# A change to a kernel

A Trainium2 kernel in raw Bass. Each change is traced through the code before it is run; then its result is given, and at the end why.

## The inputs

From the reference program:

~~~python
kernel_name = 'mk_hybrid_d1_jaxref_r8_85aea2'
~~~

The reference program's inputs, by name, type and shape:

~~~text
L0_attn_a_x: float32 [1, 2048, 256]
L0_attn_a_Wq: float32 [256, 256]
L0_attn_a_Wk: float32 [256, 256]
L0_attn_a_Wv: float32 [256, 256]
L0_attn_a_Wo: float32 [256, 256]
L0_attn_a_bo: float32 [256]
L0_attn_b_wq_w: float32 [256, 256]
L0_attn_b_wq_b: float32 [256]
L0_attn_b_wk_w: float32 [256, 256]
L0_attn_b_wk_b: float32 [256]
L0_attn_b_wkl_w: float32 [256, 64]
L0_attn_b_wkl_b: float32 [64]
L0_attn_b_wv_w: float32 [256, 256]
L0_attn_b_wv_b: float32 [256]
L0_attn_b_wvl_w: float32 [256, 64]
L0_attn_b_wvl_b: float32 [64]
L0_attn_b_upk_w: float32 [16, 64, 16]
L0_attn_b_upk_b: float32 [16, 16]
L0_attn_b_upv_w: float32 [16, 64, 16]
L0_attn_b_upv_b: float32 [16, 16]
L0_attn_b_wo_w: float32 [256, 256]
L0_attn_b_wo_b: float32 [256]
L0_ffn_gate_w: float32 [64, 256]
L0_ffn_gu_w: float32 [64, 128, 256]
L0_ffn_dp_w: float32 [64, 256, 64]
L0_ffn_sh_gate_w: float32 [64, 256]
L0_ffn_sh_up_w: float32 [64, 256]
L0_ffn_sh_down_w: float32 [256, 64]
L0_ffn_sh_gate1_w: float32 [1, 256]
~~~

## The kernel

This version passes the check below. Parts that the changes do not touch are left out, as marked.

~~~python
from contextlib import ExitStack
import numpy as np
import concourse.bass as bass
from concourse import mybir
F32 = mybir.dt.float32
F32R = mybir.dt.float32r
BF16 = mybir.dt.bfloat16
F16 = mybir.dt.float16
I32 = mybir.dt.int32
U32 = mybir.dt.uint32
ALU = mybir.AluOpType
ACT = mybir.ActivationFunctionType
AX = mybir.AxisListType
P = 128
S = 2048
E = 256
T = S // P
KC = E // P
QB = 512
# ... lines 20 to 27 left out
Q_PLACES, K_PLACES = (slice(0, 2), slice(2, 3)), (slice(0, 3, 2), slice(1, 2))
TERMS = 3
HALF = P // 2
ROW_BIAS = TERMS * D
ROW_MAX = [ROW_BIAS + 2, ROW_BIAS]
GH = 4
G = H // GH
UP, DOWN = list(range(NB)), list(range(NB))[::-1]
BLOCKS = [(g, b) for g in range(G) for b in (UP if g < G - 1 else DOWN)]
NP = 3
FILL = 256
# ... lines 39 to 41 left out
NEXP = 64
EI = 64
TOPK = 8
GC = NEXP + 2
EW = KC * 2 * EI + E // 2
HT = T // 2
HALVES = [range(HT, T), range(HT)]
SLOTS = HT * P * TOPK
# ... lines 50 to 55 stand in the diff
NRING, NOUT, NBUF, NFETCH = 5, 2, 2, 3
GATHERS = 4 * NG
EQ = TOPK // 2
SIDE = 2
PIECES = HT * TOPK // EQ
W_SPLITS = [0, 9, 18, 27, 36, 47, 58, NEXP]
EARLY = 4
# ... lines 63 to 69 stand in the diff
for _name in W_COLS:
    W_OFF[_name] = NWB
# ... lines 72 to 86 left out
    full = [(hh, [(p, r, c)]) for r in range(TPB) for c in range(b) for p in range(2) for hh in range(2)]
    diagonal = [(hh, [(0, 1, b), (1, 1, b)]) for hh in range(2)]
# ... lines 89 to 97 left out
def core_plan():
# ... lines 99 to 110 left out
    sums = [("pv", g, b, j, e) for e, (g, b, j) in enumerate(units)]
# ... lines 112 to 133 left out
        bank = max_bank_free[uses % NMAX]
# ... lines 135 to 152 left out
        if (item[4], 1) not in exps:
# ... lines 154 to 166 left out
    while any(at[k] < len(s) for k, s in enumerate(streams)):
# ... lines 168 to 177 left out
        item = streams[k][at[k]]
# ... lines 179 to 240 left out
        elif kind == "pv":
            _, g, b, j, e = item
# ... lines 243 to 250 left out
    return plan
def down_set(n):
# ... lines 253 to 261 stand in the diff
    pairs = range(PAIRS)
    map_steps = [("columns", 1)] + [(part, i) for i in range(HT) for part in ("low", "high")]
    map_steps += [("index_out", 1), ("places", 1), ("table_out", 1)]
# ... lines 265 to 267 left out
    streams = [("pool", [("gather", m) for m in range(GATHERS)]),
               ("pe", [("index", i) for i in range(HT)] + [("table", 1)]),
               ("pe", [("turn", m) for m in range(2 * NG)]),
               ("pe", [("down", n) for n in pairs]),
               ("pe", [("gate_up", n) for n in pairs]),
# ... lines 273 to 281 stand in the diff
    free = dict(FIRST)
    done = {}
    def needs(kind, n):
        if kind == "gather":
            if NG <= n < 2 * NG:
# ... lines 287 to 292 left out
        elif kind == "turn":
            yield "gather", n, LAND
            if n >= NBUF:
                yield "store", n - NBUF, 0.0
        elif kind == "index":
            yield "high", n, 0.0
        elif kind == "table":
# ... lines 300 to 309 stand in the diff
            yield "gate", n, 0.0
            if n == SINGLE + 1 - SINGLE % 2:
                yield "table_out", 1, 0.0
            elif n:
                yield "out", down_before(n), 0.0
        elif kind == "silu":
            yield "gate_up", n, 0.0
            if n >= 2:
                yield "gate", n - 2, 0.0
        elif kind == "out":
            yield "down", n, 0.0
            if n >= NOUT:
                yield "out", n - NOUT, STORED
# ... lines 323 to 333 stand in the diff
            yield "turn", n, 0.0
            if n >= NG:
                yield "gate_up", n // 2, BEHIND
# ... lines 337 to 359 left out
    while True:
        best = None
        for k, (engine, items) in enumerate(streams):
            if at[k] < len(items):
                when = ready(items[at[k]])
                if when is not None:
                    when = max(when, free[engine])
                    if best is None or when < best[0]:
                        best = (when, k)
        if best is None:
            break
        when, k = best
# ... lines 372 to 379 stand in the diff
def build(nc, A, parts="afbf"):
    plan = core_plan()
    tensor_plan, scalar_plan, vector_plan = expert_plan()
    ctx = ExitStack()
    with ctx:
        def sem(name):
            return ctx.enter_context(nc.semaphore(name))
        def tile(name, shape, dt=F32, stack=ctx):
            return stack.enter_context(nc.sbuf_tensor(f"{name}_t", shape, dt))
# ... lines 389 to 396 left out
        ident = tile("ident", [P, P])
        ones = tile("ones", [P, 1])
# ... lines 399 to 404 stand in the diff
        cut16 = tile("cut16", [P, 2, P], BF16)
        bias_cols = tile("bias_cols", [P, 10])
# ... lines 407 to 421 left out
        row_keys = [tile("row_keys0", [P, HT, NEXP], F32, routing)]
# ... lines 423 to 445 left out
        fill = tile("fill", [S // FILL, FILL], F32R, pre)
# ... lines 447 to 462 left out
        sums = tile("sums", [P, 2, QB], F32, core)
# ... lines 464 to 467 left out
        weights = tile("weights", [P, NEXP * EW], F32, moe)
        temps = ExitStack()
        tile("tokens_head", [P, TEMPS_FROM * P], F32, temps)
        logits = tile("logits", [P, T, GC], F32, temps)
        chosen = tile("chosen", [P, T, NEXP], F32, temps)
        mask16 = tile("mask16", [P, T, NEXP], F16, temps)
        col_keys = tile("col_keys", [P, HT, NEXP], F32, temps)
        top = tile("top", [P, T, TOPK], F32, temps)
        tally = tile("tally", [NEXP, P], F32, temps)
        full = tile("full", [NEXP, TOPK], F32, temps)
        gate1 = tile("gate1", [P, T], F32, temps)
        gate1_inv = tile("gate1_inv", [P, T], F32, temps)
        blocks_col = tile("blocks_col", [NEXP, 1], F32, temps)
        block_rows = tile("block_rows", [NEXP, P], F32, temps)
        spare = tile("spare", [NEXP, P], F32, temps)
        ones32 = tile("ones32", [P, P], F32, temps)
        ones16 = tile("ones16", [P, P], F16, temps)
# ... lines 485 to 491 stand in the diff
        col_split = tile("col_split", [P, 2, HT, TOPK], F16, temps)
# ... lines 493 to 499 stand in the diff
        outs = tile("outs", [P, NOUT, 2, E], F32, moe)
        silu = tile("silu", [P, 2, PW], F32, moe)
        inter = tile("inter", [P, 2, PW], F32, moe)
        fetched = tile("fetched", [P, NFETCH, 2, EW], F32, moe)
# ... lines 504 to 508 left out
        table = [silu[EI + 32 * h:EI + 32 * h + 1, 0, :].bitcast(I32) for h in range(2)]
        index = [tile(f"index{h}", [P, NG], U32, moe) for h in range(2)]
        ring = tile("ring", [P, NRING, E], F32, moe)
        row_top = tile("row_top", [P, T, TOPK], F32, moe)
        rows_of = tile("rows_of", [P, T, TOPK], U32, moe)
# ... lines 514 to 517 left out
        q_rows = nc.dram_tensor("q_rows", [E, TERMS, S], F32).ap()
        k_rows = nc.dram_tensor("k_rows", [E, TERMS, S], F32).ap()
# ... lines 520 to 564 left out
        consts_set = sem("consts_set")
        map_set = sem("map_set")
        weights_in = [sem(f"weights_in{c}") for c in range(len(W_SPLITS) - 1)]
# ... lines 568 to 573 left out
        mask_done = sem("mask_done")
        soft_step = sem("soft_step")
        route_exp = sem("route_exp")
# ... lines 577 to 582 stand in the diff
        hot_step = sem("hot_step")
        hot_done = sem("hot_done")
        bounds_ready = sem("bounds_ready")
        indexed = sem("indexed")
        index_ready = sem("index_ready")
        place_step = sem("place_step")
        placed = sem("placed")
        table_ready = sem("table_ready")
        row_done = sem("row_done")
        rows_ready = sem("rows_ready")
# ... lines 593 to 597 left out
        tile_stored = sem("tile_stored")
        gate_up_done = sem("gate_up_done")
        silu_done = sem("silu_done")
        fetch_done = sem("fetch_done")
        gated = sem("gated")
        down_done = sem("down_done")
# ... lines 604 to 608 left out
        shared_down = sem("shared_down")
        shared_scaled = sem("shared_scaled")
        shared_added = sem("shared_added")
        fetch_other = sem("fetch_other")
# ... lines 613 to 659 left out
        for item in plan:
# ... lines 661 to 666 left out
        for item in plan:
            if item[0] in ("max", "turn", "ctx", "turn_ctx", "project"):
                mu_of[item] = len(mu_of)
        MU = len(mu_of)
        PV = len(e_of) // 2
        def cut_no(layer, g, b, j):
            return (layer * len(BLOCKS) + BLOCKS.index((g, b))) * TPB + j - TPB * b
# ... lines 674 to 679 stand in the diff
            return BANK[4 + m % NBUF][:, 0:E]
# ... lines 681 to 684 left out
        def down_banks(n):
# ... lines 686 to 693 stand in the diff
            return f * len(range(slot, GATHERS, NRING))
        def turned(t, part, order=UP):
            return lambda i: t[:, part, i % KC, order[i // KC] * QB:(order[i // KC] + 1) * QB]
        LAT_OF = {"VL": slice(0, DL), "KL": slice(DL, 2 * DL)}
# ... lines 698 to 841 left out
        def inverse_std(pool, n, place):
            if n < len(phases):
                b = order_of[phases[n]][place]
                tiles = slice(b * TPB, (b + 1) * TPB)
                pool.wait_ge(aggr_done, n * T + (place + 1) * TPB)
                pool.tensor_scalar(var_eps[:, tiles], mean_var[:, tiles, 1], EPS, None, ALU.add).then_inc(eps_done, 1)
                pool.wait_ge(eps_done, n * NB + place + 1)
                pool.tensor_tensor(rstd[:, tiles], var_eps[:, tiles], minus_half[:, :].broadcast_to([P, TPB]), ALU.pow)\
                    .then_inc(rstd_done, 1)
        def experts_pool(pool, f):
            pool.wait_ge(pv_done, (f + 1) * PV)
# ... lines 853 to 869 stand in the diff
                pool.wait_ge(shared_scaled, 2 * (at + 1))
                tokens = x[:, 2 * n:2 * n + 2, :]
                pool.tensor_tensor(tokens, tokens, outs[:, n % 2, :, :], ALU.add).then_inc(shared_added, 1)
            for n in range(NSHARED):
                at = f * NSHARED + n
                pool.wait_ge(shared_up, 4 * (at + 1))
                if n >= 2:
                    pool.wait_ge(shared_down, at - 1)
# ... lines 878 to 910 left out
        def _(pool):
# ... lines 912 to 914 left out
            pool.affine_select(out=ident[:, :], in_=ident[:, :], compare_op=ALU.not_equal, fill=1.0, base=0,
                               pattern=[[-1, P]], channel_multiplier=1).then_inc(ident_ready, 1)
            pool.affine_select(out=cut[:, :], in_=cut[:, :], compare_op=ALU.is_ge, fill=NEG, base=0,
                               pattern=[[-1, P]], channel_multiplier=1).then_inc(ident_ready, 1)
# ... lines 919 to 921 left out
            pool.memset(fill[:, :].bitcast(F32), 1.0).then_inc(fill_ready, 1)
            pool.iota(steps[:, :], [[P, TOPK]], base=0, channel_multiplier=0, allow_small_or_imprecise_dtypes=True)\
                .then_inc(consts_set, 1)
            pool.wait_ge(consts_set, 1)
# ... lines 926 to 933 stand in the diff
                if opening:
# ... lines 935 to 992 left out
        def experts_act(act, f, keep_turned):
# ... lines 994 to 1009 left out
            for n in range(NSHARED):
# ... lines 1011 to 1014 left out
                for side in range(2):
                    rows = slice(side * EI, (side + 1) * EI)
                    act.activation(ring[rows, n % 2, :], BANK[n % 2][EI:P, 0:PW], ACT.Copy).then_inc(shared_up, 1)
# ... lines 1018 to 1020 left out
            shared_scale(NSHARED - 1)
            for h in range(2):
# ... lines 1023 to 1048 stand in the diff
                    if n == TEMPS_FROM:
                        act.wait_ge(index_ready, 2 * f + 2)
                        act.wait_ge(table_ready, 2 * f + 2)
                    if h == 1:
                        act.wait_ge(gate_up_done, f * PAIRS + (at + NG) // 2 + 1)
                    act.activation(tokensT[:, 0:KC * SLOTS].rearrange("p (k s) -> p k s", k=KC)[:, :, at * P:(at + 1) * P],
                                   turn_bank(n).rearrange("p (k c) -> p k c", k=KC),
                                   ACT.Copy).then_inc(tile_stored, 1)
# ... lines 1057 to 1153 left out
                    experts_act(act, n, keep_turned)
        def experts_pe(pe, f, turn, router):
# ... lines 1156 to 1162 stand in the diff
                    pe.wait_ge(shared_in, 16 * (f + 1))
                    pe.wait_ge(logits_out, NB * (f + 1))
# ... lines 1165 to 1181 left out
            def tallies(h):
                misc = map_banks(h)[2]
                pe.wait_ge(mask_done, 2 * f + h + 1)
                tiles = HALVES[h]
# ... lines 1186 to 1188 left out
            def counts(h):
                tiles = HALVES[h]
                if h == 1:
                    pe.wait_ge(shared_up, 4 * NSHARED * (f + 1))
                    pe.wait_ge(shared_scaled, 2 * NSHARED * (f + 1))
                for bank in map_banks(h)[0:2]:
                    by_tile = bank.rearrange("p (t e) -> p t e", t=HT)
                    pe.matmul(by_tile, earlier16[:, :], mask16[:, tiles.start:tiles.stop, :], start=True, stop=False,
# ... lines 1197 to 1213 stand in the diff
                pe.wait_ge(hot_done, 2 * (g + 1))
                for k in range(TOPK):
                    last = pe.matmul(out, hot[i % 2][:, k // SIDE, 0:P, k % SIDE], hot[i % 2][:, k // SIDE, P:P + NEXP, k % SIDE],
                                     start=first and k == 0, stop=final and k == TOPK - 1, skip_group_check=True)
                last.then_inc(indexed, 1)
            def table_row(h, out):
                pe.wait_ge(place_step, 8 * (2 * f + h + 1))
# ... lines 1221 to 1228 left out
            shared_gate_up(2)
            shared_out(1)
# ... lines 1231 to 1237 stand in the diff
                    shared_gate_up(i + 4)
# ... lines 1239 to 1245 stand in the diff
                elif kind == "table":
                    table_row(1, BANK[3])
                elif kind == "turn":
                    slot = n % NRING
                    if n == 0:
                        pe.wait_ge(keys_done, 4 * f + 2)
# ... lines 1252 to 1258 left out
                elif kind == "gate_up":
                    if n >= NBUF:
                        pe.wait_ge(gated, 2 * (f * PAIRS + n - NBUF + 1))
                    bank = gate_up_bank(n)
                    h, j = half_of(n)
                    if n == 0:
                        pe.wait_ge(index_ready, 2 * f + 1)
                        pe.wait_ge(bounds_ready, f + 1)
# ... lines 1267 to 1285 stand in the diff
                elif kind == "down":
                    pe.wait_ge(gated, 2 * (f * PAIRS + n + 1))
                    if n == 0:
                        pe.wait_ge(keys_done, 4 * (f + 1))
                        pe.wait_ge(bounds_ready, f + 1)
                    if n == SINGLE + 1 - SINGLE % 2:
                        pe.wait_ge(index_ready, 2 * f + 2)
                        pe.wait_ge(table_ready, 2 * f + 2)
                    elif n:
                        pe.wait_ge(out_ready, f * PAIRS + down_before(n) + 1)
                    for blk in range(2):
# ... lines 1297 to 1303 stand in the diff
        def _(pe):
            def bank_of(u):
# ... lines 1306 to 1314 left out
            def turn(phase, place, u, source):
# ... lines 1316 to 1510 left out
        def experts_dve(dve, f, statistics, normalise, projection):
# ... lines 1512 to 1520 left out
            def masks(h):
                tiles = slice(HALVES[h].start, HALVES[h].stop)
# ... lines 1523 to 1527 left out
                dve.tensor_tensor(mask16[:, tiles, :], chosen[:, tiles, :], logits[:, tiles, 0:NEXP], ALU.not_equal)\
                    .then_inc(mask_done, 1)
            def exponents():
                dve.wait_ge(top_done, HT * (2 * f + 2))
                for h in range(2):
                    tiles = slice(HALVES[h].start, HALVES[h].stop)
# ... lines 1534 to 1564 stand in the diff
                dve.tensor_single_scalar(col_int[:, 2, :], col_int[:, 0, :], P - 1, op=ALU.bitwise_and).then_inc(col_step, 1)
                dve.wait_ge(col_step, step + 2)
                dve.tensor_copy(col_split[:, 0, :, :].rearrange("p t k -> p (t k)"), col_int[:, 1, :]).then_inc(col_step, 1)
                dve.wait_ge(col_step, step + 3)
                dve.tensor_copy(col_split[:, 1, :, :].rearrange("p t k -> p (t k)"), col_int[:, 2, :]).then_inc(col_step, 1)
                dve.wait_ge(col_step, step + 5)
# ... lines 1571 to 1588 left out
            def block_table(h, sums):
                step = 8 * (2 * f + h)
                dve.tensor_scalar(past[:, 0, :], sums[:, 0:NEXP], row_starts[:, 0:1], None, ALU.is_le).then_inc(place_step, 1)
                dve.wait_ge(place_step, step + 1)
                dve.tensor_reduce(places[:, 0:1], past[:, 0, :], AX.X, ALU.add).then_inc(place_step, 1)
                dve.tensor_tensor(past[:, 1, :], sums[:, NEXP:2 * NEXP], past[:, 0, :], ALU.mult).then_inc(place_step, 1)
                dve.wait_ge(place_step, step + 3)
                dve.tensor_reduce(places[:, 1:2], past[:, 1, :], AX.X, ALU.add).then_inc(place_step, 1)
# ... lines 1597 to 1621 stand in the diff
                dve.wait_ge(soft_step, 9 * f + 1)
                dve.reciprocal(gate1_inv[:, :], gate1[:, :]).then_inc(soft_step, 1)
            def shares():
                dve.wait_ge(route_exp, 3 * f + 3)
                for h in range(2):
                    tiles = slice(HALVES[h].start, HALVES[h].stop)
                    dve.tensor_tensor(route[h][:, :, :], route[h][:, :, :], mask16[:, tiles, :], ALU.mult).then_inc(soft_step, 1)
                for h in range(2):
                    tiles = slice(HALVES[h].start, HALVES[h].stop)
# ... lines 1631 to 1640 left out
            masks(0)
            logits_of(2)
# ... lines 1643 to 1650 stand in the diff
            exponents()
            column_keys(0)
            columns(0)
            for i in range(HT):
                low_hots(0, i)
                high_hots(0, i)
# ... lines 1657 to 1669 stand in the diff
                at, half = first // TOPK, slice(first % TOPK, first % TOPK + EQ)
                t = HALVES[h][at]
                step = STEPS * f + 3 * i + h
                if i:
                    dve.wait_ge(weight_step, step)
# ... lines 1675 to 1682 left out
                if i % PIECES == PIECES - 1:
                    tiles = slice(HALVES[h].start, HALVES[h].stop)
# ... lines 1685 to 1691 left out
            for kind, n in vector_plan:
# ... lines 1693 to 1701 left out
                elif kind == "places":
                    dve.wait_ge(bounds_ready, f + 1)
                    block_table(1, bounds)
                elif kind == "table_out":
                    table_out(1, BANK[3])
                elif kind == "rows":
                    rows(n)
                elif kind == "shares":
# ... lines 1710 to 1727 stand in the diff
                    if n >= 2:
                        dve.wait_ge(down_done, at - 1)
                    elif n == 0:
                        dve.wait_ge(shared_down, NSHARED * (f + 1))
# ... lines 1732 to 1951 left out
    gate_up = np.concatenate([f["gu_w"], np.concatenate([f["sh_gate_w"], f["sh_up_w"]], 0)[None]], 0)
    gate_up = gate_up.reshape(NEXP + 1, P, KC, P).transpose(3, 0, 2, 1).reshape(P, NEXP + 1, KC * P)
    down = np.concatenate([f["dp_w"], f["sh_down_w"][None]], 0)
    down = down.reshape(NEXP + 1, 2, P, EI).transpose(1, 3, 0, 2).reshape(P, NEXP + 1, P)
    experts = np.concatenate([gate_up, down], 2).reshape(P, (NEXP + 1) * EW)
# ... lines 1957 to 1973 left out
~~~

## The check

Each version is built for the chip and then run in the instruction-level simulator with its race detector on. The run must end, and the outputs must be finite and agree with the reference within bounds. A version can fail by a data race, a semaphore race, a deadlock, NaN or inf, wrong values, a read of memory that it has not written, or a refusal by the build. The simulator fills memory that was never written with NaN and refuses most reads of bytes that still belong to an earlier tile. The race detector takes semaphore waits and drains, with what follows from them, as order. Queue order serves between TensorE's matmuls and transposes, except in the row-tile case below; on another engine it does not order a compute instruction's write after an earlier compute instruction's read, whatever the distance. It also counts as data races, when nothing orders them, two engines on one PSUM bank and 32-partition quadrant, reads included; two matmuls from different row tiles of one tiling mode into one bank and quadrant; and two Pool instructions in which different Q7 cores both read or both write the same 16 partitions, the cores being counted from each operand's start partition. A wait on an engine's compute instruction covers its earlier compute instructions. Most reads of SBUF or PSUM bytes last written under another tensor's name are refused, padding included.

## Change 1, to the kernel above

~~~diff
--- before.py
+++ after.py
@@ -50,6 +50,9 @@
 NG = SLOTS // P
 NBLK = 2 * NG
 NPAIR = NBLK // 2
+FIXED = NEXP // 2
+MARK = 32768.0
+MAP_SETS = 13
 NSHARED = T // 2
 PAIRS = 2 * NPAIR
 PW = 2 * P
@@ -63,7 +66,6 @@
 TEMPS_FROM = 32
 LAST_LOAD = 24
 SINGLE = 20
-OTHER_FROM = NPAIR // 2
 W_COLS = {"q": E, "k": E, "v": E, "kl": 2 * DL, "vl": DL, "upk": E, "upv": E}
 W_CHUNKS = {"q": KC, "k": KC, "v": KC, "kl": KC, "vl": KC, "upk": 1, "upv": 1}
 W_OFF, NWB = {}, 0
@@ -253,9 +255,15 @@
     return 0 if n < SINGLE else n % NBUF
 def down_before(n):
     return max(k for k in range(n) if down_set(k) == down_set(n))
+def own_weights(n):
+    return n % NPAIR < FIXED
+def loose_no(n):
+    return n // NPAIR * (NPAIR - FIXED) + n % NPAIR - FIXED
+def loose_pair(v):
+    return v // (NPAIR - FIXED) * NPAIR + FIXED + v % (NPAIR - FIXED)
 def expert_plan():
     LAND, STORED, LOADED, SIGNAL, BEHIND = 2.4, 3.2, 6.0, 0.15, 2.5
-    COST = {"gather": 1.27, "turn": 0.35, "gate_up": 0.8, "down": 0.5, "index": 0.65, "table": 0.6, "fetch": 1.15,
+    COST = {"gather": 1.27, "turn": 0.35, "gate_up": 0.8, "down": 0.5, "index": 0.65, "table": 0.6, "fetch": 0.58,
             "store": 0.4, "silu": 0.4, "out": 0.61, "gate": 0.88, "other": 0.6, "columns": 3.4, "low": 0.75, "high": 0.95, "index_out": 0.3,
             "places": 2.2, "table_out": 0.5, "rows": 2.2, "shares": 4.0, "weights": 1.4, "combine": 0.5}
     FIRST = {"pool": 0.0, "pe": 10.0, "act": 4.5, "dve": 13.0}
@@ -273,9 +281,9 @@
                ("act", [("store", m) for m in range(2 * NG)]),
                ("act", [("silu", n) for n in pairs]),
                ("act", [("out", n) for n in pairs]),
-               ("act", [("fetch", n) for n in pairs]),
+               ("act", [("fetch", n) for n in pairs if not own_weights(n)]),
                ("dve", [("gate", n) for n in pairs]),
-               ("dve", [("other", n) for n in pairs if n >= OTHER_FROM]),
+               ("dve", [("other", n) for n in pairs if not own_weights(n)]),
                ("dve", [("combine", n) for n in range(2 * NG)]),
                ("dve", map_steps),
                ("dve", pieces)]
@@ -300,10 +308,15 @@
             yield "places", 1, 0.0
         elif kind == "gate_up":
             h, j = n // NPAIR, n % NPAIR
-            yield "fetch", n, 0.0
-            if n >= OTHER_FROM:
+            if not own_weights(n):
+                yield "fetch", n, 0.0
                 yield "other", n, 0.0
-            yield "store", h * NG + min(2 * j + 2, NG - 1), 0.0
+            elif h == 0 and 2 * j + 1 >= W_SPLITS[-2]:
+                yield "weights", PIECES - 1, LOADED
+                yield "out", LAST_LOAD, LOADED
+            if j == 0 and h == 1:
+                yield "table_out", 1, 0.0
+            yield "store", h * NG + min(2 * j + 1, NG - 1), 0.0
             if n >= NBUF:
                 yield "gate", n - NBUF, 0.0
         elif kind == "down":
@@ -323,11 +336,9 @@
             if n >= LAST_LOAD + NOUT:
                 yield "weights", PIECES - 1, STORED
         elif kind in ("fetch", "other"):
-            if n >= NFETCH:
-                yield "down", n - NFETCH, 0.0
-            if 2 * n + 1 >= W_SPLITS[-2]:
-                yield "weights", PIECES - 1, LOADED
-                yield "out", LAST_LOAD, LOADED
+            v = loose_no(n)
+            if v >= NFETCH:
+                yield "down", loose_pair(v - NFETCH), 0.0
             if n >= NPAIR:
                 yield "table_out", 1, 0.0
         elif kind == "store":
@@ -372,8 +383,7 @@
         engine, items = streams[k]
         item = items[at[k]]
         at[k] += 1
-        halved = 0.5 if item[0] == "fetch" and item[1] >= OTHER_FROM else 1.0
-        free[engine] = done[item] = when + COST[item[0]] * halved
+        free[engine] = done[item] = when + COST[item[0]]
         orders[engine].append(item)
     assert all(at[k] == len(items) for k, (_, items) in enumerate(streams))
     return orders["pe"], orders["act"], orders["dve"]
@@ -399,6 +409,7 @@
         steps = tile("steps", [P, TOPK])
         token_ids = tile("token_ids", [P, T])
         row_starts = tile("row_starts", [P, 1])
+        loose_starts = tile("loose_starts", [P, 1])
         minus_half = tile("minus_half", [P, 1])
         var_eps = tile("var_eps", [P, T])
         ident16 = tile("ident16", [P, 2, P], BF16)
@@ -485,7 +496,7 @@
         earlier16 = tile("earlier16", [P, P], F16, temps)
         columns16 = tile("columns16", [P, P, SIDE], F16, temps)
         tile("tokens_middle", [P, NG * P // 2 + P], F32, temps)
-        bounds = tile("bounds", [P, P], F32, temps)
+        bounds = tile("bounds", [P, P + TOPK], F32, temps)
         hot = [tile(f"hot{i}", [P, TOPK // SIDE, P + NEXP, SIDE], F16, temps) for i in range(2)]
         col_top = tile("col_top", [P, HT, TOPK], F32, temps)
         col_int = tile("col_int", [P, 3, HT * TOPK], I32, temps)
@@ -493,7 +504,12 @@
         past = tile("past", [P, 2, NEXP], F32, temps)
         places = tile("places", [P, 2], F32, temps)
         diagonal = tile("diagonal", [P, 2, P], F32, temps)
-        earlier = tile("earlier", [NEXP, NEXP], F32, temps)
+        earlier = tile("earlier", [NEXP, P], F32, temps)
+        later = tile("later", [NEXP, NEXP], F32, temps)
+        own = tile("own", [NEXP, P], F32, temps)
+        over = tile("over", [NEXP, P], F32, temps)
+        own_rows = tile("own_rows", [P, NEXP], F32, temps)
+        beyond = tile("beyond", [P, 2, NEXP], F32, temps)
         up_to = tile("up_to", [NEXP, NEXP], F32, temps)
         temps.close()
         tokensT = tile("tokensT", [P, KC * SLOTS + P], F32, moe)
@@ -577,6 +593,8 @@
         tallied = sem("tallied")
         count_step = sem("count_step")
         based = sem("based")
+        beyond_set = sem("beyond_set")
+        moved_on = sem("moved_on")
         keys_done = sem("keys_done")
         col_done = sem("col_done")
         col_step = sem("col_step")
@@ -674,6 +692,8 @@
         def block_no(layer, g, b):
             return layer * G * NB + BLOCKS.index((g, b))
         FRESH_LOADS, LOADS = (4, 2), (6, 4)
+        COUNT_STEPS = 7
+        OWN_AT, SLOTS_AT, ROWS_AT, INDEX_AT = 2 * P, 2 * P + TOPK, 2 * P + TOPK + NEXP, 2 * P + TOPK + 2 * NEXP
         def map_banks(h):
             return ([BANK[4], BANK[5], BANK[6]], [BANK[0], BANK[1], BANK[7]])[h]
         def turn_bank(m):
@@ -686,8 +706,11 @@
             return exp_banks[down_set(n)][:, :, 0:PW]
         def half_of(n):
             return n // NPAIR, n % NPAIR
-        def fetches_of(f, n):
-            return f * (PAIRS + OTHER_FROM) + n + min(n, OTHER_FROM)
+        def expert_weights(n, blk):
+            if own_weights(n):
+                e = 2 * (n % NPAIR) + blk
+                return weights[:, e * EW:(e + 1) * EW]
+            return fetched[:, loose_no(n) % NFETCH, blk, :]
         def ring_uses(m):
             return m // NRING
         def ring_base(f, slot):
@@ -853,17 +876,24 @@
             pool.memset(tokensT[:, KC * SLOTS:KC * SLOTS + P], 0.0).then_inc(pad_set, 1)
             for whole in (ones32, ones16, earlier16):
                 pool.memset(whole[:, :], 1.0).then_inc(map_set, 1)
-            for corner in (earlier, up_to):
+            for corner in (earlier, later, up_to):
                 pool.memset(corner[:, :], 1.0).then_inc(map_set, 1)
             pool.iota(columns16[:, :, :], [[1, P], [0, SIDE]], base=0, channel_multiplier=0, allow_small_or_imprecise_dtypes=True)\
                 .then_inc(map_set, 1)
-            pool.wait_ge(map_set, 9 * f + 6)
+            pool.iota(own_rows[:, :], [[P, NEXP]], base=0, channel_multiplier=0, allow_small_or_imprecise_dtypes=True)\
+                .then_inc(map_set, 1)
+            pool.wait_ge(map_set, MAP_SETS * f + 8)
             pool.affine_select(out=earlier16[:, :], in_=earlier16[:, :], compare_op=ALU.is_ge, fill=0.0, base=-1,
                                pattern=[[1, P]], channel_multiplier=-1).then_inc(map_set, 1)
             pool.affine_select(out=earlier[:, :], in_=earlier[:, :], compare_op=ALU.is_ge, fill=0.0, base=-1,
-                               pattern=[[1, NEXP]], channel_multiplier=-1).then_inc(map_set, 1)
+                               pattern=[[1, P]], channel_multiplier=-1).then_inc(map_set, 1)
+            pool.affine_select(out=later[:, :], in_=later[:, :], compare_op=ALU.is_ge, fill=0.0, base=0,
+                               pattern=[[-1, NEXP]], channel_multiplier=1).then_inc(map_set, 1)
             pool.affine_select(out=up_to[:, :], in_=up_to[:, :], compare_op=ALU.is_ge, fill=0.0, base=0,
                                pattern=[[1, NEXP]], channel_multiplier=-1).then_inc(map_set, 1)
+            pool.wait_ge(map_set, MAP_SETS * f + 9)
+            pool.affine_select(out=earlier16[:, :], in_=earlier16[:, :], compare_op=ALU.not_equal, fill=MARK, base=0,
+                               pattern=[[1, P]], channel_multiplier=-1).then_inc(map_set, 1)
             inverse_std(pool, norm_of["f", f], NB - 1)
             def shared_sum(n):
                 at = f * NSHARED + n
@@ -926,8 +956,10 @@
             pool.memset(steps[:, 0:1], -1.0).then_inc(consts_set, 1)
             pool.iota(token_ids[:, :], [[P, T]], base=0, channel_multiplier=1, allow_small_or_imprecise_dtypes=True)\
                 .then_inc(consts_set, 1)
-            pool.iota(row_starts[:, :], [[0, 1]], base=0, channel_multiplier=P, allow_small_or_imprecise_dtypes=True)\
+            pool.iota(row_starts[:, :], [[0, 1]], base=-NEXP * P, channel_multiplier=P, allow_small_or_imprecise_dtypes=True)\
                 .then_inc(consts_set, 1)
+            pool.wait_ge(consts_set, 4)
+            pool.tensor_scalar(loose_starts[:, :], row_starts[:, :], 0.0, None, ALU.max).then_inc(consts_set, 1)
             def attention(kind, layer):
                 pool.wait_ge(fill_ready, 2)
                 opening = norm_of[kind, layer] == 0
@@ -1023,26 +1055,24 @@
                 act.wait_ge(soft_step, 9 * f + 3 + h)
                 act.activation(route[h][:, :, :], route[h][:, :, :], ACT.Exp).then_inc(route_exp, 1)
             act.wait_ge(shared_added, NSHARED * (f + 1))
-            fetches, landed = {}, set()
+            fetches = {}
             for kind, n in scalar_plan:
                 if kind == "fetch":
                     h, j = half_of(n)
-                    if j == 0:
+                    if j == FIXED:
                         act.wait_ge(table_ready, 2 * f + h + 1)
-                    for c in range(len(W_SPLITS) - 1):
-                        if h == 0 and W_SPLITS[c] <= 2 * j + 1 and c not in landed:
-                            landed.add(c)
-                            act.wait_ge(weights_in[c], 16 * (f + 1))
+                        for sem_in in weights_in:
+                            act.wait_ge(sem_in, 16 * (f + 1))
                     if j % 2 == 0:
                         _, experts = nc.values_load_multi_w_load_instructions(
                             table[h][:, 2 * j:2 * j + 4], engines=(mybir.EngineType.Activation,), min_val=0,
                             max_val=NEXP * EW - EW, skip_runtime_bounds_check_because="clamped where the table is made")
-                        fetches[n], fetches[n + 1] = experts[0:2], experts[2:4]
-                    if n >= NFETCH:
-                        act.wait_ge(down_done, f * PAIRS + n - NFETCH + 1)
-                    for blk in range(2 if n < OTHER_FROM else 1):
-                        act.activation(fetched[:, n % NFETCH, blk, :], weights[:, bass.ds(fetches[n][blk], EW)], ACT.Copy)\
-                            .then_inc(fetch_done, 1)
+                        fetches[n], fetches[n + 1] = experts[0], experts[2]
+                    v = loose_no(n)
+                    if v >= NFETCH:
+                        act.wait_ge(down_done, f * PAIRS + loose_pair(v - NFETCH) + 1)
+                    act.activation(fetched[:, v % NFETCH, 0, :], weights[:, bass.ds(fetches[n], EW)], ACT.Copy)\
+                        .then_inc(fetch_done, 1)
                 elif kind == "store":
                     h, at = n // NG, n % NG
                     act.wait_ge(tile_turned, f * 2 * NG + n + 1)
@@ -1156,7 +1186,7 @@
             for place in range(AHEAD, NB):
                 turn(("f", f), place, route_turn[f] + KC * place, xn_route)
                 router(f, place)
-            pe.wait_ge(map_set, 9 * (f + 1))
+            pe.wait_ge(map_set, MAP_SETS * (f + 1))
             def shared_gate_up(n):
                 at = f * NSHARED + n
                 if n == 0:
@@ -1197,17 +1227,21 @@
                               skip_group_check=True)
                     for i, t in enumerate(tiles[:-1]):
                         pe.matmul(by_tile[:, i + 1:HT, :], ones16[:, :],
-                                  mask16[:, t:t + 1, :].broadcast_to([P, HT - 1 - i, NEXP]), start=False, stop=False,
-                                  skip_group_check=True)
+                                  mask16[:, t:t + 1, :].broadcast_to([P, HT - 1 - i, NEXP]), start=False,
+                                  stop=bank is map_banks(h)[1] and i == HT - 2, skip_group_check=True)
             def bases(h):
-                cols_bank, rows_bank, misc = map_banks(h)
-                pe.wait_ge(count_step, 5 * (2 * f + h + 1))
-                for bank, of in ((cols_bank, tally), (rows_bank, block_rows)):
-                    pe.matmul(bank.rearrange("p (t e) -> p t e", t=HT), of[:, :],
-                              earlier[:, :].rearrange("p (o e) -> p o e", o=1).broadcast_to([NEXP, HT, NEXP]),
-                              start=False, stop=True, skip_group_check=True)
+                cols_bank, _, misc = map_banks(h)
+                pe.wait_ge(count_step, COUNT_STEPS * (2 * f + h + 1))
+                pe.matmul(cols_bank.rearrange("p (t e) -> p t e", t=HT), own[:, :],
+                          earlier[:, 0:NEXP].rearrange("p (o e) -> p o e", o=1).broadcast_to([NEXP, HT, NEXP]),
+                          start=False, stop=True, skip_group_check=True)
+                pe.matmul(misc[:, OWN_AT:OWN_AT + 1], earlier[:, :], own[:, 0:1], start=True, stop=True)
+                to = misc[:, SLOTS_AT:SLOTS_AT + NEXP]
+                pe.matmul(to, own[:, :], later[:, :], start=True, stop=False, skip_group_check=True)
+                pe.matmul(to, over[:, :], earlier[:, 0:NEXP], start=False, stop=True, skip_group_check=True)
                 pe.matmul(misc[:, P:P + NEXP], block_rows[:, :], up_to[:, :], start=True, stop=True)
-                pe.matmul(misc[:, P + NEXP:2 * P], spare[:, :], ident[0:NEXP, 0:NEXP], start=True, stop=True)\
+                pe.matmul(misc[:, P + NEXP:2 * P], spare[:, :], ident[0:NEXP, 0:NEXP], start=True, stop=True)
+                pe.matmul(misc[:, ROWS_AT:ROWS_AT + NEXP], block_rows[:, :], earlier[:, 0:NEXP], start=True, stop=True)\
                     .then_inc(based, 1)
             def index_tile(h, i, out, first, final):
                 g = HT * (2 * f + h) + i
@@ -1231,7 +1265,7 @@
             shared_gate_up(3)
             tallies(1)
             for i in range(HT):
-                index_tile(0, i, map_banks(0)[2][:, 2 * P:2 * P + NEXP], i == 0, i == HT - 1)
+                index_tile(0, i, map_banks(0)[2][:, INDEX_AT:INDEX_AT + NEXP], i == 0, i == HT - 1)
                 if i + 2 < NSHARED:
                     shared_out(i + 2)
                 if i + 4 < NSHARED:
@@ -1239,7 +1273,7 @@
             table_row(0, map_banks(0)[2])
             counts(1)
             bases(1)
-            starts_of = {}
+            starts_of, landed = {}, set()
             for kind, n in tensor_plan:
                 if kind == "index":
                     index_tile(1, n, BANK[2][:, 0:NEXP], n == 0, n == HT - 1)
@@ -1267,19 +1301,22 @@
                     if j == 0:
                         pe.wait_ge(pad_set, f + 1)
                         pe.wait_ge(table_ready, 2 * f + h + 1)
-                    pe.wait_ge(tile_stored, f * 2 * NG + h * NG + min(2 * j + 3, NG))
+                    pe.wait_ge(tile_stored, f * 2 * NG + h * NG + min(2 * j + 2, NG))
+                    for c in range(len(W_SPLITS) - 1):
+                        if n < FIXED and W_SPLITS[c] <= 2 * j + 1 and c not in landed:
+                            landed.add(c)
+                            pe.wait_ge(weights_in[c], 16 * (f + 1))
                     if j % 2 == 0:
                         _, starts = nc.values_load_multi_w_load_instructions(
                             table[h][:, P + 2 * j:P + 2 * j + 4], engines=(mybir.EngineType.PE,), min_val=0,
                             max_val=SLOTS, skip_runtime_bounds_check_because="clamped where the table is made")
                         starts_of[n], starts_of[n + 1] = starts[0:2], starts[2:4]
                     for blk in range(2):
-                        if blk == 0 or n < OTHER_FROM:
-                            pe.wait_ge(fetch_done, fetches_of(f, n) + blk + 1)
-                        else:
-                            pe.wait_ge(fetch_other, f * (PAIRS - OTHER_FROM) + n - OTHER_FROM + 1)
+                        if not own_weights(n):
+                            pe.wait_ge((fetch_done, fetch_other)[blk], loose_no(f * PAIRS + n) + 1)
+                        expert = expert_weights(n, blk)
                         for k in range(KC):
-                            last = pe.matmul(bank[:, blk * P:(blk + 1) * P], fetched[:, n % NFETCH, blk, k * P:(k + 1) * P],
+                            last = pe.matmul(bank[:, blk * P:(blk + 1) * P], expert[:, k * P:(k + 1) * P],
                                              tokensT[:, bass.ds(starts_of[n][blk] + k * SLOTS, P)],
                                              start=k == 0, stop=k == KC - 1)
                     last.then_inc(gate_up_done, 1)
@@ -1297,7 +1334,7 @@
                         for side in range(2):
                             rows = slice(side * EI, (side + 1) * EI)
                             last = pe.matmul(down_bank(n, side)[:, blk * P:(blk + 1) * P],
-                                             inter[rows, n % 2, blk * P:(blk + 1) * P], fetched[rows, n % NFETCH, blk, KC * P:EW],
+                                             inter[rows, n % 2, blk * P:(blk + 1) * P], expert_weights(n, blk)[rows, KC * P:EW],
                                              start=True, stop=True)
                     last.then_inc(down_done, 1)
         @block.tensor
@@ -1534,31 +1571,46 @@
                     dve.tensor_tensor(route[h][:, :, :], logits[:, tiles, 0:NEXP],
                                       top[:, tiles, 0:1].broadcast_to([P, HT, NEXP]), ALU.subtract).then_inc(soft_step, 1)
             def counted(h):
-                step = 5 * (2 * f + h)
+                step = COUNT_STEPS * (2 * f + h)
                 dve.wait_ge(tallied, 2 * f + h + 1)
                 dve.tensor_copy(tally[:, :], map_banks(h)[2][0:NEXP, 0:P]).then_inc(count_step, 1)
                 dve.wait_ge(count_step, step + 1)
+                dve.tensor_scalar(own[:, :], tally[:, :], float(P), None, ALU.min).then_inc(count_step, 1)
+                dve.tensor_scalar(over[:, :], tally[:, :], -float(P), 0.0, ALU.add, ALU.max).then_inc(count_step, 1)
                 dve.tensor_scalar(full[:, :], steps[0:NEXP, :], tally[:, 0:1], None, ALU.is_lt).then_inc(count_step, 1)
-                dve.wait_ge(count_step, step + 2)
-                dve.tensor_reduce(blocks_col[:, :], full[:, :], AX.X, ALU.add).then_inc(count_step, 1)
-                dve.wait_ge(count_step, step + 3)
+                dve.wait_ge(count_step, step + 4)
+                dve.tensor_reduce(blocks_col[:, :], full[:, 1:TOPK], AX.X, ALU.add).then_inc(count_step, 1)
+                dve.wait_ge(count_step, step + 5)
                 dve.tensor_scalar(block_rows[:, :], ones32[0:NEXP, :], blocks_col[:, 0:1], float(P), ALU.mult, ALU.mult)\
                     .then_inc(count_step, 1)
-                dve.wait_ge(count_step, step + 4)
-                dve.tensor_tensor(spare[:, :], tally[:, :], block_rows[:, :], ALU.subtract).then_inc(count_step, 1)
+                dve.wait_ge(count_step, step + 6)
+                dve.tensor_tensor(spare[:, :], over[:, :], block_rows[:, :], ALU.subtract).then_inc(count_step, 1)
+            def by_tile(rows):
+                return rows.rearrange("p (t e) -> p t e", t=HT)
+            def each_tile(row):
+                return row.rearrange("p (o e) -> p o e", o=1).broadcast_to([P, HT, NEXP])
+            def moved(h, which):
+                to = chosen[:, which * HT:(which + 1) * HT, :]
+                dve.scalar_tensor_tensor(out=to, in0=by_tile(map_banks(h)[1]), scalar=MARK + P, in1=each_tile(beyond[:, which, :]),
+                                         op0=ALU.is_ge, op1=ALU.mult).then_inc(moved_on, 1)
+                return to
             def column_keys(h):
-                tiles = slice(HALVES[h].start, HALVES[h].stop)
-                dve.wait_ge(based, 2 * f + h + 1)
-                dve.wait_ge(mask_done, 2 * f + h + 1)
-                dve.scalar_tensor_tensor(out=col_keys[:, :, :], in0=map_banks(h)[0].rearrange("p (t e) -> p t e", t=HT),
-                                         scalar=1.0, in1=mask16[:, tiles, :], op0=ALU.add, op1=ALU.mult).then_inc(keys_done, 1)
+                done = 2 * f + h
+                dve.wait_ge(based, done + 1)
+                dve.wait_ge(mask_done, 2 * f + 2)
+                dve.tensor_scalar(beyond[:, 0, :], map_banks(h)[2][:, SLOTS_AT:SLOTS_AT + NEXP], -float(P), None, ALU.add)\
+                    .then_inc(beyond_set, 1)
+                dve.wait_ge(beyond_set, 2 * done + 1)
+                to = moved(h, 0)
+                dve.wait_ge(moved_on, 3 * done + 1)
+                dve.tensor_tensor(col_keys[:, :, :], by_tile(map_banks(h)[0]), to, ALU.add).then_inc(keys_done, 1)
             def columns(h):
                 dve.wait_ge(keys_done, 4 * f + 2 * h + 1)
                 for i in range(HT):
                     dve.max(col_top[:, i, :], col_keys[:, i, :]).then_inc(col_done, 1)
                 step = 5 * (2 * f + h)
                 dve.wait_ge(col_done, HT * (2 * f + h + 1))
-                dve.tensor_scalar(col_int[:, 0, :], col_top[:, :, :].rearrange("p t k -> p (t k)"), -1.0, None, ALU.add)\
+                dve.tensor_scalar(col_int[:, 0, :], col_top[:, :, :].rearrange("p t k -> p (t k)"), -MARK, None, ALU.add)\
                     .then_inc(col_step, 1)
                 dve.wait_ge(col_step, step + 1)
                 dve.tensor_single_scalar(col_int[:, 1, :], col_int[:, 0, :], 7, op=ALU.arith_shift_right).then_inc(col_step, 1)
@@ -1597,25 +1649,36 @@
                 dve.tensor_scalar(places[:, 0:1], places[:, 0:1], float(NEXP - 1), float(EW), ALU.min, ALU.mult)\
                     .then_inc(place_step, 1)
                 dve.wait_ge(place_step, step + 4)
-                dve.tensor_scalar(places[:, 1:2], places[:, 1:2], row_starts[:, 0:1], float(SLOTS), ALU.add, ALU.min)\
+                dve.scalar_tensor_tensor(out=places[:, 1:2], in0=sums[:, 2 * NEXP:2 * NEXP + 1], scalar=loose_starts[:, 0:1],
+                                         in1=places[:, 1:2], op0=ALU.add, op1=ALU.add).then_inc(place_step, 1)
+                dve.wait_ge(place_step, step + 5)
+                dve.tensor_scalar(diagonal[:, 0, :], ident[:, :], places[:, 0:1], None, ALU.mult).then_inc(place_step, 1)
+                dve.wait_ge(place_step, step + 6)
+                dve.tensor_scalar(diagonal[:, 1, :], ident[:, :], places[:, 1:2], float(SLOTS), ALU.mult, ALU.min)\
                     .then_inc(place_step, 1)
-                for c in range(2):
-                    dve.wait_ge(place_step, step + 5 + c)
-                    dve.tensor_scalar(diagonal[:, c, :], ident[:, :], places[:, c:c + 1], None, ALU.mult).then_inc(place_step, 1)
             def table_out(h, bank):
                 dve.wait_ge(placed, 2 * f + h + 1)
                 dve.tensor_copy(table[h], bank[32 * h:32 * h + 1, 0:2 * P]).then_inc(table_ready, 1)
+            def row_moves(h):
+                dve.wait_ge(based, 2 * f + h + 1)
+                dve.scalar_tensor_tensor(out=beyond[:, 1, :], in0=map_banks(h)[2][:, ROWS_AT:ROWS_AT + NEXP],
+                                         scalar=float((NEXP - 1) * P), in1=own_rows[:, :], op0=ALU.add, op1=ALU.subtract)\
+                    .then_inc(beyond_set, 1)
             def place_keys(h):
-                tiles = slice(HALVES[h].start, HALVES[h].stop)
-                dve.scalar_tensor_tensor(out=row_keys[h][:, :, :], in0=map_banks(h)[1].rearrange("p (t e) -> p t e", t=HT),
-                                         scalar=1.0, in1=mask16[:, tiles, :], op0=ALU.add, op1=ALU.mult).then_inc(keys_done, 1)
+                done = 2 * f + h
+                dve.wait_ge(beyond_set, 2 * done + 2)
+                to = moved(h, 1)
+                dve.wait_ge(moved_on, 3 * done + 2)
+                dve.tensor_tensor(to, to, each_tile(own_rows[:, :]), ALU.add).then_inc(moved_on, 1)
+                dve.wait_ge(moved_on, 3 * done + 3)
+                dve.tensor_tensor(row_keys[h][:, :, :], by_tile(map_banks(h)[1]), to, ALU.add).then_inc(keys_done, 1)
             def rows(h):
                 tiles = slice(HALVES[h].start, HALVES[h].stop)
                 dve.wait_ge(keys_done, 4 * f + 2 * h + 2)
                 for i, t in enumerate(HALVES[h]):
                     dve.max(row_top[:, t, :], row_keys[h][:, i, :]).then_inc(row_done, 1)
                 dve.wait_ge(row_done, HT * (2 * f + h + 1))
-                dve.tensor_scalar(rows_of[:, tiles, :], row_top[:, tiles, :], -1.0, None, ALU.add).then_inc(rows_ready, 1)
+                dve.tensor_scalar(rows_of[:, tiles, :], row_top[:, tiles, :], -MARK, None, ALU.add).then_inc(rows_ready, 1)
             def gates():
                 dve.wait_ge(route_exp, 3 * f + 1)
                 dve.tensor_scalar(gate1[:, :], gate1[:, :], 1.0, None, ALU.add).then_inc(soft_step, 1)
@@ -1643,8 +1706,8 @@
             logits_of(3)
             dve.wait_ge(logits_out, NB * (f + 1))
             gates()
-            dve.wait_ge(consts_set, 4)
-            dve.wait_ge(map_set, 9 * (f + 1))
+            dve.wait_ge(consts_set, 5)
+            dve.wait_ge(map_set, MAP_SETS * (f + 1))
             counted(0)
             top_experts(1)
             masks(1)
@@ -1657,13 +1720,15 @@
                 if i == HT // 2:
                     counted(1)
             dve.wait_ge(indexed, HT * (2 * f + 1))
-            dve.tensor_copy(index[0][:, :], map_banks(0)[2][:, 2 * P:2 * P + NEXP]).then_inc(index_ready, 1)
-            block_table(0, map_banks(0)[2][:, P:2 * P])
+            dve.tensor_copy(index[0][:, :], map_banks(0)[2][:, INDEX_AT:INDEX_AT + NEXP]).then_inc(index_ready, 1)
+            row_moves(0)
+            block_table(0, map_banks(0)[2][:, P:2 * P + TOPK])
             place_keys(0)
             table_out(0, map_banks(0)[2])
             column_keys(1)
+            row_moves(1)
             place_keys(1)
-            dve.tensor_copy(bounds[:, :], map_banks(1)[2][:, P:2 * P]).then_inc(bounds_ready, 1)
+            dve.tensor_copy(bounds[:, :], map_banks(1)[2][:, P:2 * P + TOPK]).then_inc(bounds_ready, 1)
             STEPS = 6 * PIECES + 2
             def weights_of(i):
                 h, first = i // PIECES, i % PIECES * EQ
@@ -1710,18 +1775,21 @@
                     shares()
                 elif kind == "other":
                     h, j = half_of(n)
-                    if n == OTHER_FROM:
+                    if j == FIXED:
+                        dve.wait_ge(table_ready, 2 * f + h + 1)
                         for sem_in in weights_in:
                             dve.wait_ge(sem_in, 16 * (f + 1))
-                    if j == 0:
-                        dve.wait_ge(table_ready, 2 * f + h + 1)
                     if j % 2 == 0:
                         _, experts = nc.values_load_multi_w_load_instructions(
                             table[h][:, 2 * j:2 * j + 4], engines=(mybir.EngineType.DVE,), min_val=0,
                             max_val=NEXP * EW - EW, skip_runtime_bounds_check_because="clamped where the table is made")
                         others[n], others[n + 1] = experts[1], experts[3]
-                    dve.wait_ge(down_done, f * PAIRS + n - NFETCH + 1)
-                    dve.tensor_copy(fetched[:, n % NFETCH, 1, :], weights[:, bass.ds(others[n], EW)]).then_inc(fetch_other, 1)
+                    v = loose_no(n)
+                    if v >= NFETCH:
+                        dve.wait_ge(down_done, f * PAIRS + loose_pair(v - NFETCH) + 1)
+                    else:
+                        dve.wait_ge(shared_down, NSHARED * (f + 1))
+                    dve.tensor_copy(fetched[:, v % NFETCH, 1, :], weights[:, bass.ds(others[n], EW)]).then_inc(fetch_other, 1)
                 elif kind == "gate":
                     at = f * PAIRS + n
                     dve.wait_ge(silu_done, at + 1)
~~~

### Trace

1. Hunks in order.
 - Constants: FIXED=32, MARK=32768, MAP_SETS=13; OTHER_FROM goes.
 - Helpers own_weights, loose_no, loose_pair. `expert_plan`: fetch cost 0.58, fetch/other streams only for loose pairs, `needs` of gate_up, fetch and other rewritten.
 - Tiles: loose_starts, bounds widened by 8, earlier to [64,128], later, own, over, own_rows, beyond. Semaphores beyond_set, moved_on.
 - Column offsets OWN_AT=256, SLOTS_AT=264, ROWS_AT=328, INDEX_AT=392; expert_weights.
 - Pool: map_set up to 13, MARK on the diagonal of earlier16, row_starts shifted, consts_set 5.
 - Act: fetch only blk 0 of loose pairs, waits on weights_in at j==FIXED.
 - PE: counts, bases, index column, gate_up and down operands.
 - DVE: counted, moved, column_keys, block_table, row_moves, place_keys, rows, bounds, other.

2. Sizes. HT=8, SLOTS=8192, NG=64, NBLK=128, NPAIR=64, PAIRS=128. Own pairs are j=0..31, loose j=32..63. `loose_no(32)=0`, `loose_no(63)=31`, `loose_no(96)=32`; `loose_no(f*PAIRS+n)` adds 64 per layer. The fetch counts match.

3. map_set: 3 whole + 3 corners + columns16 + own_rows = 8, wait 8; four selects give 12, wait 9 covers the first select of earlier16, and the MARK select gives 13. 32768 fits fp16. Closed.

4. Key arithmetic. The bank holds p + MARK·mask. Columns add own[<e] for p<128; beyond 128 the moved term adds own[≥e]+over[<e]−128, giving total own + over[<e] + p−128. Rows: e·128+p, or 8192 + block_rows[<e] + p−128, since 8064 is (NEXP−1)·P. Unselected keys stay below 32768. Loose blocks never exceed 64, because each expert's ceil(t/128)−1 is below t/128. Values hold.

5. block_table: increments are past, reduce, mult, reduce, min, stt, two diagonals = 8, matching `8 * (2 * f + h + 1)`. Start for p<64 is own[<p]; for p≥64 total own plus loose offset, clamped to 8192. The stt has one PSUM tensor input. Closed. counted has 7 increments, waits at +1, +4, +5, +6 cover tally, full, blocks_col, block_rows and over.

6. DVE reuse of `chosen`: moved(0,0) waits mask_done 2f+2, so both mask reads are done. moved(1,1) overwrites bytes read by the row_keys add of half 0. Is that read waited for? column_keys(1) waits beyond_set ≥3, whose increment follows that add on DVE. Closed.

7. Bank 6: column_keys(0) reads SLOTS_AT before the hots that index_tile waits for; row_moves(0) precedes the place_step 8 that table_row(0) waits for. Bank 7 reads finish before bounds_ready. bounds copies columns 257..263, which bases does not write; earlier writers of that bank lie in left-out lines, so this stays a small open risk.

8. Temps overlay: the tiles after tokens_middle start at about byte 49472 and add about 12.3 KB, ending near 61.8 KB, below the pad at 65536. Act's tile 32 waits index_ready and table_ready 2f+2, later than all new readers. Closed.

9. tokensT: own block e starts at ≤128e, so pair j needs 2j+2 tiles, as waited. Store of half 1 tile `at` waits for gate_up (at+64)//2+1; loose block 64+i starts at ≥128i because each overflowing expert has 128 own slots. Closed.

10. The plan. For fetch and other the needs now read `v = loose_no(n)`, `if v >= NFETCH: yield "down", loose_pair(v - NFETCH)`, `if n >= NPAIR: yield "table_out"`. For n=32, v=0: no need at all. The removed lines were `yield "weights", PIECES - 1, LOADED` and `yield "out", LAST_LOAD, LOADED`. What do the engines really wait for there? Act at j==FIXED: `for sem_in in weights_in: act.wait_ge(sem_in, 16 * (f + 1))`, all seven chunks. DVE the same.

11. Running the planner by hand. Act is free at 4.5; stores need turns (PE from 10.0), silu needs gate_up, out needs down. fetch(32) is ready at once, so it is chosen at 4.5, then 33 at 5.08 and 34 at 5.66. These lead the Act order. DVE is free at 13.0; other(32) has no need and its stream precedes map_steps and pieces, with a strict `when < best[0]` comparison; no gate is ready before turns and gate_up. So other(32) comes at 13.0, ahead of ("weights", 15), and its 15 predecessors cost 1.4 each.

12. Can chunk 6 (experts 58..63) land before that? Its DMA is in left-out lines. The printed dependency model says what it needs: gate_up of an own pair with 2j+1 ≥ 58 yields weights PIECES−1 and out LAST_LOAD, each with LOADED, and the old fetch did likewise. `out` n ≥ 26 needs weights 15 with STORED, which fits a store queue that places this load before the store of output 24. So chunk 6 waits for DVE's weights(15) and Act's outputs before out(24).

13. The cycle: Act stands at fetch(32) waiting weights_in[6]; these outputs are behind it. DVE stands at other(32) on the same semaphore; weights(15) is behind it. Each queue is in order, so neither producer is reached. Even one of the two dependencies suffices. PE then stalls at its early downs, as gate(0) is behind other(32) too. The planner cannot see this, because it models no weights_in wait for these items; its assertion passes.

14. Weighing: arithmetic, counts and banks hold. The unwritten-column question on bounds is only possible. The dropped plan needs put a wait for the last weight chunk ahead of the work that releases that chunk, on every schedule, since the order is fixed at build. The residual doubt is the unseen issue of chunk 6. The forecast is a hang in the first expert layer.

Verdict before the run: it deadlocks (chance of passing: 10 in 100).

### Result

The version deadlocked.

~~~text
DeadlockException: Deadlock detected!
simulate(): machine quiescent with 5 timeline(s) still parked — deadlock:
  Core 0: ACT waits for SP, SP waits for ACT.
  Core 0: ACT is stuck at I-4798 (TensorLoad, kernel.py:1067): weights_in6 (Sem163) is 0 and must be >= 16. SP I-350 (DMACopy, kernel.py:742) would add 16, but comes 24 instructions after I-302, where SP is stuck; 1 more instruction would add to it.
  Core 0: SP is stuck at I-302 (DMACopy, kernel.py:764): out_ready (Sem206) is 0 and must be >= 1. ACT I-4844 (Activation, kernel.py:1097) would add 1, but comes 17 instructions after I-4798, where ACT is stuck; 255 more instructions would add to it.
  Core 0: DVE is stuck at I-30974 (TensorLoad, kernel.py:1783): weights_in6 (Sem163) is 0 and must be >= 16. SP I-350 (DMACopy, kernel.py:742) would add 16, but comes 24 instructions after I-302, where SP is stuck; 1 more instruction would add to it.
  Core 0: PL is stuck at I-1350 (RegisterMove, just before kernel.py:930): tile_turned (Sem199) is 2 and must be >= 3. PE I-14008 (Matmult, kernel.py:1291) would add 1, but comes 2 instructions after I-14006, where PE is stuck; 253 more instructions would add to it.
  Core 0: PE is stuck at I-14006 (EventSemaphore, just before kernel.py:1291): tile_stored (Sem200) is 0 and must be >= 1. ACT I-4828 (Activation, kernel.py:1084) would add 1, but comes 8 instructions after I-4798, where ACT is stuck; 255 more instructions would add to it.
~~~

## Trying a fix

Steps 10 to 13 found it. ACT (I-4798) and DVE (I-30974) want 16 of `weights_in6`; SP's load I-350 is behind I-302, which needs `out_ready` from ACT I-4844, itself behind I-4798. The plan must place every `fetch` and `other` after `weights` PIECES - 1 and `out` LAST_LOAD.

~~~diff
--- before.py
+++ after.py
@@ -340,4 +340,6 @@
             if v >= NFETCH:
                 yield "down", loose_pair(v - NFETCH), 0.0
+            yield "weights", PIECES - 1, LOADED
+            yield "out", LAST_LOAD, LOADED
             if n >= NPAIR:
                 yield "table_out", 1, 0.0
~~~

Both engines now meet `fetch` 32 and `other` 32 only after `out` 24 and `weights` 15, so SP can reach chunk 6. Own pairs 0 to 24 need no fetch, so no new cycle forms in the plan. DVE had already passed the widened `bounds` copy. What remains is the untested part behind the hang: reuse of `fetched`, block starts of half 1, later layers, and waits in left-out lines. These are moderate risks. Chance of passing: 77 in 100.

The patched version passed the check.

The run confirms that the restored order ends the hang and that the later work, `bounds` included, passes the simulator; it was not run on a chip. The patch cures the fault: the planned order itself changes. It gives up only planning the first loose copies before `out` 24 and `weights` 15. That the last chunk needs `weights` 15 rests on left-out lines, and no run tested that `yield` alone.

## Why change 1 failed

The rule is from the code and the message: a wait must not precede, on its own queue, work that its producer needs. Before the change, the needs under `if 2 * n + 1 >= W_SPLITS[-2]:` held back `fetch` 29, and every later fetch followed it in its stream. A chip would hang as well: the Trainium skill's page "Debugging Trainium Hangs" lists unsatisfiable semaphore waits as a cause (not run).

The trace in hindsight. Steps 10 to 13 decided it: the dropped needs, `fetch` 32 at 4.5, and all seven chunks awaited.

Step 13 is false at "PE then stalls at its early downs". PE waits for the first `tile_stored`, before a turn's matmul; no down was reached.

Step 12 rested on left-out DMA lines. The message confirms that SP stands at the wait for the first output, ahead of the load. It shows no link from weights 15 to the load, and the passing run does not show one either, since the patch restored both needs together.

The order of `other` 32 before gate 0 in steps 11 and 13 is settled: DVE reached it while `tile_stored` was 0. Step 7's doubt about `bounds` is answered for the simulator: the patched version still copies those columns, and it passed.

To carry over. When a change removes needs from a planner that fixes queue order, list every semaphore the emitted item still waits on, and follow what its producer waits for: any of that work that stands on the same queue must be planned earlier there, and no chain through other queues may lead back to work behind the wait.
